# A change to a kernel

A Trainium2 kernel in raw Bass. Each change is traced through the code before it is run; then its result is given, and at the end why.

## The inputs

From the reference program:

~~~python
kernel_name = 'mk_gnn_preln_d4_gnn_r16_606a63'
~~~

The reference program's inputs, by name, type and shape:

~~~text
x: float32 [3125, 64]
src: int32 [100000]
dst: int32 [100000]
edge_type_8: int32 [100000]
edge_weight: float32 [100000]
edge_weight_n2: float32 [100000]
L0_gnn_W: float32 [64, 64]
L0_gnn_b: float32 [64]
L0_gnn_deg_coeff: float32 [2]
L0_gnn_coeff_param: float32 [3]
L0_gnn_scale_param: float32 [1]
L1_gnn_W_self: float32 [64, 64]
L1_gnn_b_self: float32 [64]
L1_gnn_W: float32 [8, 64, 64]
L1_gnn_att_src: float32 [8, 64]
L1_gnn_att_dst: float32 [8, 64]
L1_gnn_bias: float32 [8, 64]
L2_gnn_We1: float32 [128, 128]
L2_gnn_be1: float32 [128]
L2_gnn_We2: float32 [128, 1]
L2_gnn_be2: float32 [1]
L2_gnn_Wn1: float32 [192, 128]
L2_gnn_bn1: float32 [128]
L2_gnn_Wn2: float32 [128, 64]
L2_gnn_bn2: float32 [64]
L3_gnn_W_l: float32 [64, 256]
L3_gnn_b_l: float32 [256]
L3_gnn_W_r: float32 [64, 256]
L3_gnn_b_r: float32 [256]
L3_gnn_att: float32 [4, 64]
L3_gnn_bias_gat: float32 [64]
L3_gnn_gamma1: float32 [64]
L3_gnn_beta1: float32 [64]
L3_gnn_W1: float32 [64, 256]
L3_gnn_b1: float32 [256]
L3_gnn_W2: float32 [256, 64]
L3_gnn_b2: float32 [64]
L3_gnn_gamma2: float32 [64]
L3_gnn_beta2: float32 [64]
~~~

## The kernel

This version passes the check below. Parts that the changes do not touch are left out, as marked.

~~~python
from contextlib import ExitStack
import concourse.bass as bass
from concourse import mybir
ALU = mybir.AluOpType
ACT = mybir.ActivationFunctionType
AX = mybir.AxisListType
F32 = mybir.dt.float32
I32 = mybir.dt.int32
BF16 = mybir.dt.bfloat16
P = 128
N = 3125
NT = 25
NP = P * NT
# ... lines 14 to 16 left out
T = 784
EP = P * T
# ... lines 19 to 21 left out
D = 64
R = 8
H = 4
# ... lines 25 to 27 left out
NB = 5
NBATCH = NT // NB
BC = NB * P
# ... lines 31 to 33 left out
W = 7 * K
GW, NW = W // K, T // W
PB = 112
PIECES = T // PB
# ... lines 38 to 57 left out
        self.engine, self.count = engine, {}
    def done(self, instruction, semaphore):
        self.count[semaphore.name] = self.count.get(semaphore.name, 0) + 1
        instruction.then_inc(semaphore, 1)
        self.engine.wait_ge(semaphore, self.count[semaphore.name])
class Beats:
    def __init__(self, engine, semaphore, each):
        self.engine, self.semaphore, self.each, self.g, self.k = engine, semaphore, each, 0, each
# ... lines 66 to 71 left out
    def wait(self, back=0):
# ... lines 73 to 75 left out
    def done(self, instruction):
        self.add(instruction)
        self.wait()
# ... lines 79 to 84 left out
def quads(engine, body, apart=0):
# ... lines 86 to 102 left out
def gnn_program(nc, x, src, dst, etype, adj_v, deg_v, w0, b0, deg_coeff, coeff_param, scale_param,
# ... lines 104 to 106 left out
    with ExitStack() as ctx:
        def sb(name, shape, dt=F32):
            return ctx.enter_context(nc.sbuf_tensor(name, shape, dt))
        def sem(name):
            return ctx.enter_context(nc.semaphore(name))
        def dram(name, shape):
            return nc.dram_tensor(name, shape, F32).ap()
        tab0, tab1 = dram("tab0", [NP, D]), dram("tab1", [NP * R, D])
        weights0 = dram("weights0", [CELLS + EP, 1])
        tab2, tab3 = dram("tab2", [NP, W2]), dram("tab3", [NP, W3])
        put1 = dram("put1", [EP + NP, 2 * R])
        put2, put3 = dram("put2", [EP + NP, HID]), dram("put3", [EP + NP, W3])
        rows1, rows2, rows3 = dram("rows1", [NP, 2 * R]), dram("rows2", [NP, HID]), dram("rows3", [NP, W3])
        spill1, spill3 = dram("spill1", [EP, D]), dram("spill3", [EP, HD])
# ... lines 121 to 126 stand in the diff
        base = base_sb[:, 0:T]
        etypef = sb("etypef", [P, T])
        ns = sb("ns", [P, T])
# ... lines 130 to 133 left out
        score_sb = sb("score", [P, NP])
        hst_c = score_sb[:, 0:NB * D].rearrange("p (j c) -> p j c", c=D)
        hT_c = score_sb[:, NB * D:NB * D + BC].rearrange("p (j n) -> p j n", n=P)
        score = score_sb[:, 0:H * T].rearrange("p (h t) -> p h t", t=T)
        dst0, piece_dst, due = sb("dst0", [P, 1], I32), sb("piece_dst", [P, PIECES], I32), sb("due", [1, P], I32)
# ... lines 139 to 145 stand in the diff
        xn, hn, agg = (sb(n, [P, NT, D]) for n in ("xn", "hn", "agg"))
        lnv = sb("lnv", [P, 4, NT])
        per_dst, limit, rnv = sb("per_dst", [P, TILES]), sb("limit", [P, TILES]), sb("rnv", [P, 2, TILES])
# ... lines 149 to 152 left out
        zero = sb("zero", [P, K * W3 // 2])
        iota_row = sb("iota_row", [P, NT * R])
        piece_row = sb("piece_row", [P, PIECES])
# ... lines 156 to 159 left out
        tails, heads, cin = sb("tails", [P, R]), sb("heads", [P, R]), sb("cin", [P, P])
# ... lines 161 to 173 left out
        lowest = sb("lowest", [P, D])
        arena = sb("arena", [P, AREA])
        psum = ctx.enter_context(nc.psum_tensor("psum", [P, 8, 512], F32))
        def area(at, *shape):
            n = 1
            for s in shape:
                n *= s
            assert at + n <= AREA
            v = arena[:, at:at + n]
            if len(shape) == 2:
                v = v.rearrange("p (a b) -> p a b", b=shape[1])
            if len(shape) == 3:
                v = v.rearrange("p (a b c) -> p a b c", b=shape[1], c=shape[2])
            return v
# ... lines 188 to 197 left out
        row, row_at, row_loads, at = {}, {}, [], 0
        for name, width, source in names:
# ... lines 200 to 203 left out
        def over(ap, *shape):
            return ap.to_broadcast(list(shape))
        dext = area(0, T + 2)
# ... lines 207 to 209 left out
        tmpa, tmpb, srcf = area(3200, T), area(4000, T + 1), area(4800, T)
# ... lines 211 to 227 left out
        signed = area(16896, 2, NP // 4)
        wh = area(18496, NT, D)
        wh_unit = area(20096, TILES, D)
        squares = area(0, NP)[0:D, :]
        unit_squares = area(22200, TILES, D)
        hn_all = hn[:, :, :].rearrange("p i c -> p (i c)")
        piece_rows = hn_all[:, 0:PIECES * P].rearrange("p (w a c) -> p w a c", a=2, c=D)
        total0 = agg[:, :, :].rearrange("p i c -> p (i c)")
        g1, ds = quad(25200, D), area(12600, T, 2 * R)
# ... lines 237 to 246 left out
        src_place = agg_all[:, 500:500 + T // 2].bitcast(BF16)
        ident_b = agg_all[:, 900:964].bitcast(BF16)
# ... lines 249 to 254 stand in the diff
        red1 = area(4700, NB, D)
        tb2 = area(0, NB, W2)
# ... lines 257 to 259 left out
        agg2 = area(17100, NT, 2 * D)
        mst2, mT2, hidT2 = area(20300, NB, 2 * D), area(21000, BC), area(21700, BC)
# ... lines 262 to 264 left out
        pr3, rs3, zl3 = area(17100, K, HD), area(19200, K, H), area(19300, K, H)
        f3, spare3, late3 = area(19400, H, T), area(22600, T), area(23400, T)
# ... lines 267 to 272 left out
        zero0_out, zero_out, zero3_out = sem("zero0_out"), sem("zero_out"), sem("zero3_out")
# ... lines 274 to 282 left out
        kept = [sem(f"kept{s}") for s in range(4)]
        states_out = [sem(f"states_out{s}") for s in range(4)]
# ... lines 285 to 291 stand in the diff
        result_out = sem("result_out")
        padded, zeroed, consts = sem("padded"), sem("zeroed"), sem("consts")
        vec, turns = sem("vec"), sem("turns")
        plus_in, plus_out = sem("plus_in"), sem("plus_out")
        hot, counted, tallied, indices = (sem(n) for n in ("hot", "counted", "tallied", "indices"))
# ... lines 297 to 299 left out
        mixed_a, taken_a = sem("mixed_a"), sem("taken_a")
        staged_m, hidden, hidden_up, lifted_m, turned_m = sem("staged_m"), sem("hidden"), sem("hidden_up"), sem("lifted_m"), sem("turned_m")
# ... lines 302 to 312 left out
        made1, filled1, weights_set = sem("made1"), sem("filled1"), sem("weights_set")
# ... lines 314 to 318 left out
        resets, state_rows = sem("resets"), sem("state_rows")
        ended = sem("ended")
# ... lines 321 to 327 stand in the diff
        def groups_at(s):
            return (NG - s + 3) // 4
# ... lines 330 to 345 left out
        def parts(s):
# ... lines 347 to 351 left out
        def batches_ahead(engine, prepare, body, early=False, finish=None):
# ... lines 353 to 365 left out
        by_node = "(p i) c -> p i c"
        by_edge = "(p t) c -> p t c"
        def group_rows(table, g, groups=1):
            return table[0:EP, :].rearrange(by_edge, t=T)[:, bass.ds(g * K, groups * K), :]
        def states_before(n, s):
            return groups_at(s) * (n if s % 2 == 0 else min(n, 2))
        def clear(engine, table, count, width, semaphore):
            engine.dma_start(table.rearrange("p (n w) -> p n w", w=width),
                             over(zero[:, 0:width].unsqueeze(1), P, count, width)).then_inc(semaphore, 16)
        def clear_columns(engine, table, at, columns, parts, semaphore):
            engine.dma_start(table[0:EP, :].rearrange(by_edge, t=T)[:, bass.ds(at, columns), :].rearrange("p t c -> p (t c)").rearrange("p (n w) -> p n w", n=parts),
                             over(zero[:, 0:columns * table.shape[1] // parts].unsqueeze(1), P, parts, columns * table.shape[1] // parts)).then_inc(semaphore, 16)
# ... lines 378 to 381 left out
        def last_block_load(engine, tile, array):
# ... lines 383 to 386 left out
            engine.dma_start(tile[rest:rest + 1, (PIECES - 1) * P:(PIECES - 1) * P + E % P], array[whole + rest * P:E].unsqueeze(0)).then_inc(blocks_in, 16)
        block = ctx.enter_context(nc.Block())
        @block.sync
        def _(sp):
# ... lines 391 to 395 left out
            with nc.allow_non_contiguous_dma(reason="the last edge of each early window"):
                sp.dma_start(ends_w[0:1, :], dst[W * P - 1:EARLY * W * P:W * P].unsqueeze(0)).then_inc(ends_in, 16)
            def edge_load(tile, array):
                for lo, hi in ((0, SPREAD), (SPREAD, P - 1)):
                    sp.dma_start(tile[lo:hi, 0:T], array[lo * T:hi * T].rearrange("(p t) -> p t", t=T)).then_inc(edges_in, 16)
                sp.dma_start(tile[P - 1:P, 0:EL], array[EP - T:E].unsqueeze(0)).then_inc(edges_in, 16)
            def edge_loads():
                sp.wait_ge(padded, 8)
                edge_load(ints[:, 1:T + 1], dst)
                with nc.allow_non_contiguous_dma(reason="one neighbour of each partition's edges"):
                    sp.dma_start(ints[1:P, 0:1], dst[T - 1::T].unsqueeze(1)).then_inc(edges_in, 16)
                    sp.dma_start(ints[0:P - 1, T + 1:T + 2], dst[T::T].unsqueeze(1)).then_inc(edges_in, 16)
# ... lines 408 to 433 left out
            for at, tile in enumerate(ORDER):
# ... lines 435 to 442 left out
                elif tile < NT:
                    last = sp.value_load(due[0:1, tile * 5 + 4:tile * 5 + 5], min_val=16 * K, max_val=NW * 16 * K)
                else:
                    last = (tile - NT + 1) * (PB // W) * 16 * K
                if tile not in LATE:
                    for u in range(GW):
                        sp.wait_ge(added[u], last)
                sp.dma_start(cells[:, at % 3, :], weights0[0:CELLS, :].rearrange("(r n) c -> r (n c)", n=NP)[tile * P:tile * P + P, :]
# ... lines 451 to 457 left out
            sp.dma_start(rows1.rearrange(by_node, i=NT), dn1).then_inc(rows_out, 16)
# ... lines 459 to 461 left out
            sp.dma_start(ds, put1[0:EP, :].rearrange(by_edge, t=T)).then_inc(ds_in, 16)
            def spill1a(g, s, use):
                sp.wait_ge(got[s], use * 16 * K + 16 * K)
                sp.dma_start(group_rows(spill1, g), g1[:, s, :, :]).then_inc(kept[s], 16)
            def load1a(g, s, uses):
                if late(g, 4):
                    ring_load("1a", g, s, (got[s], uses[0] * 16 * K))
# ... lines 469 to 474 stand in the diff
                sp.sem_inc(turns, 1)
                sp.dma_start(tab2.rearrange(by_node, i=NT)[:, bass.ds(b * NB, NB), :], tb2).then_inc(tab_out, 16)
                at = bass.ds(b * NB, NB)
                sp.dma_start(rows2.rearrange(by_node, i=NT)[:, at, :], bn_rows[:, at, :]).then_inc(rows_out, 16)
# ... lines 479 to 490 left out
                sp.dma_start(rows[:, s, :, :], group_rows(put_rows, g)).then_inc(loaded[s], 16)
            def load2(g, s, uses):
# ... lines 493 to 498 stand in the diff
                sp.sem_inc(turns, 1)
                sp.dma_start(tab3.rearrange(by_node, i=NT)[:, bass.ds(b * NB, NB), :], tb3[:, bass.ds(b * NB, NB), :]).then_inc(tab_out, 16)
                at = bass.ds(b * NB, NB)
                sp.dma_start(rows3.rearrange(by_node, i=NT)[:, at, :], xr_rows[:, at, :]).then_inc(rows_out, 16)
# ... lines 503 to 511 left out
                    sp.wait_ge(made3b, g - 3)
                sp.dma_start(gc3[:, s, :, :], group_rows(spill3, g)).then_inc(loaded[s], 16)
            for s in range(4):
# ... lines 515 to 520 stand in the diff
            sp.wait_ge(result_out, 32)
        @block.gpsimd
        def _(pool):
            tally = Tally(pool)
            tally.done(pool.memset(ones[:, :], 1.0), consts)
            tally.done(pool.memset(ident[:, :], 0.0), consts)
            tally.done(pool.affine_select(out=ident[:, :], in_=ident[:, :], compare_op=ALU.not_equal, fill=1.0, base=0,
                                          pattern=[[-1, P]], channel_multiplier=1), consts)
            tally.done(pool.affine_select(out=lower[:, :], in_=ones[:, :], compare_op=ALU.is_gt, fill=0.0, base=0,
                                          pattern=[[-1, P]], channel_multiplier=1), consts)
            tally.done(pool.affine_select(out=upper[:, :], in_=ones[:, :], compare_op=ALU.is_gt, fill=0.0, base=0,
                                          pattern=[[1, P]], channel_multiplier=-1), consts)
            tally.done(pool.affine_select(out=valid[:, :], in_=ones[:, :], compare_op=ALU.is_ge, fill=0.0, base=NV - 1,
                                          pattern=[[0, P]], channel_multiplier=-1), consts)
            tally.done(pool.iota(iota_row[:, :], pattern=[[1, NT * R]], base=0, channel_multiplier=0,
                                 allow_small_or_imprecise_dtypes=True), consts)
            tally.done(pool.iota(piece_row[:, :], pattern=[[P, PIECES]], base=NP, channel_multiplier=1,
                                 allow_small_or_imprecise_dtypes=True), consts)
            tally.done(pool.iota(trash, pattern=[[1, T]], base=CELLS, channel_multiplier=T,
                                 allow_small_or_imprecise_dtypes=True), consts)
            tally.done(pool.iota(node_trash[:, :], pattern=[[1, NT]], base=EP, channel_multiplier=NT,
                                 allow_small_or_imprecise_dtypes=True), consts)
            for full in (hT_full, wrel_full, we1_full, wlr_full, wa_full, wla_full):
                tally.done(pool.memset(full[D:P, :, :], 0.0), consts)
            for full in (wself_full, wn1h_full, wf1_full):
                tally.done(pool.memset(full[D:P, :], 0.0), consts)
            tally.done(pool.memset(hT_full[D:D + 1, :, :], 1.0), consts)
            def ready(*waits):
                for semaphore, value in waits:
                    need(pool, semaphore, value)
                pool.sem_inc(turns, 1)
            def put(n, table, rows, batch=None):
                for i in range(NT) if batch is None else range(batch * NB, batch * NB + NB):
                    pool.indirect_dma_start(out=table[:, :], out_offset=bass.IndirectOffsetOnAxis(ap=zidx[:, i:i + 1], axis=0),
                                            in_=rows[:, i, :], in_offset=None).then_inc(put_out, 16)
            def hold(n, table, rows, index=dst0[:, 0:1]):
                pool.indirect_dma_start(out=rows, out_offset=None, in_=table[:, :],
                                        in_offset=bass.IndirectOffsetOnAxis(ap=index, axis=0)).then_inc(hold_in, 16)
            def gather(n, table, rows, word, h):
                for k in range(K):
# ... lines 561 to 573 stand in the diff
                                            in_offset=bass.IndirectOffsetOnAxis(ap=index[:, i:i + 1], axis=0)).then_inc(landed[i // NB], 16)
            def collect(n, table, index, rows, before=None):
                for i in range(NT):
                    if before is not None and i and i % NB == 0:
                        ready((agg_in, 16 * (before + i)))
                    pool.indirect_dma_start(out=rows[:, i, :], out_offset=None, in_=table[:, :],
                                            in_offset=bass.IndirectOffsetOnAxis(ap=index[:, i:i + 1], axis=0)).then_inc(agg_in, 16)
            def add0(w):
                if w:
                    ready((apart, w * 2 + 2 * GW + 2))
                for u in range(GW):
                    if w == 0:
                        ready((apart, u * 2 + 3))
                    if w:
                        ready((added[u], w * 16 * K))
                    g = w * GW + u
                    for k in range(K):
                        pool.indirect_dma_start(out=weights0[:, :], out_offset=bass.IndirectOffsetOnAxis(ap=words0[:, g, k:k + 1], axis=0),
                                                in_=words0f[:, g, K + k:K + k + 1], in_offset=None).then_inc(added[u], 16)
            pool.wait_ge(fill_due_set, 1)
            for w in range(NW):
                if w < EARLY:
                    last = pool.value_load(fill_due[0:1, w:w + 1], min_val=3, max_val=NT + 2)
                    pool.wait_ge(zero0_out, last)
# ... lines 598 to 600 left out
                if w == 5:
                    ready((tab_out, 16))
                    for piece in range(PIECES):
                        hold(0, tab0, wh_unit[:, NT + piece, :], piece_dst[:, piece:piece + 1])
            for b in range(NBATCH):
                ready((taken, 5 + b + 1), *(((zero_out, 16 * ZEROS),) if b == 0 else ()))
                put(1, put1, dn1, b)
            ready((rows_out, 16 * 1))
            hold(1, rows1, dinit1)
            ready((tab_out, 16 * (1 + 1 * NBATCH)))
            def gather1(g, s, uses):
                ready((ring_in[s], uses[0] * 16 + 16), *(((kept[s], uses[0] * 16),) if late(g, 4) else ()))
                gather("1a", tab1, g1, M_REL, s)
# ... lines 614 to 621 stand in the diff
                put(2, put2, bn_rows, b)
            ready((rows_out, 16 * (1 + NBATCH)), (tab_out, 16 * (1 + 2 * NBATCH)), (put_out, 16 * 2 * NT))
            hold(2, rows2, hold2)
            def gather2(g, s, uses):
                ready((ring_in[s], (uses[0] + past("2", s)) * 16 + 16),
# ... lines 627 to 633 stand in the diff
                put(3, put3, xr_rows, b)
            ready((rows_out, 16 * (1 + 2 * NBATCH)), (tab_out, 16 * (1 + 3 * NBATCH)), (put_out, 16 * 3 * NT))
            hold(3, rows3, hold3)
            def gather3(g, s, uses):
                ready((ring_in[s], (uses[0] + past("3a", s)) * 16 + 16),
# ... lines 639 to 642 left out
            def messages3(g, s, uses):
                ready((loaded[s], uses[0] * 16 + 16 * (1 + after(3, s))), *(((heads3, g - 1),) if late(g, 2) else ()))
                for k in range(KD, K):
                    message = pool.tensor_tensor(y3[:, s % 2, k, :].rearrange("p (h c) -> p h c", c=D),
                                                 gc3[:, s, k, 0:HD].rearrange("p (h c) -> p h c", c=D),
# ... lines 648 to 654 stand in the diff
        def _(act):
            block_load(act, deg_b, deg_v)
# ... lines 657 to 668 left out
            act.activation(sc[:, 4:7], sc[:, 4:7], ACT.Exp).then_inc(plus_out, 1)
            act.wait_ge(zeroed, 2)
# ... lines 671 to 676 stand in the diff
            act.dma_start(xn[0:NV, :, :], x.rearrange(by_node, i=NT)).then_inc(x_in, 16)
            for tile, array in ((w0_sb[:, 0, :], w0), (w0_sb[:, 1, :], w0), (wself_sb[:, :], w_self), (wn1m_sb[0:D, :], wn1[D:2 * D, :]), (wn1m_sb[D:2 * D, :], wn1[0:D, :]), (wn1h_sb[:, :], wn1[2 * D:, :]),
# ... lines 679 to 687 left out
            with nc.allow_non_contiguous_dma(reason="bias columns"):
                act.dma_start(colb[:, 0:1], bn1.unsqueeze(1)).then_inc(params_in, 16)
                act.dma_start(colb[:, 1:3], b_f1.rearrange("(a p) -> p a", a=2)).then_inc(params_in, 16)
                for half in range(2):
                    act.dma_start(colb[half * D:(half + 1) * D, 3:4], b0.unsqueeze(1)).then_inc(params_in, 16)
# ... lines 693 to 695 left out
            def deviation_of(use, b):
                act.wait_ge(root_in, use + 1)
# ... lines 698 to 711 left out
            act.dma_start(tab0.rearrange(by_node, i=NT), wh).then_inc(tab_out, 16)
            act.wait_ge(norms_up, 1)
            act.activation(per_src, bank(0, 7)[:, 0:NP], ACT.Sqrt).then_inc(norm_out, 1)
# ... lines 715 to 745 left out
            act.dma_start(betas[0:EP, :].rearrange(by_edge, t=T), ds).then_inc(beta_out, 16)
# ... lines 747 to 752 left out
            def messages1(g, s, use, again):
# ... lines 754 to 756 left out
                else:
                    act.wait_ge(loaded[s], use * 16 + 16)
                if again:
                    act.wait_ge(filled1, (g - 3) * K + 1)
                    act.wait_ge(states_out[s], use * 16)
# ... lines 762 to 764 left out
            def keep1c(g, s):
                act.wait_ge(filled1, g * K + K)
                act.dma_start(group_rows(state1, g), y1[:, s, :, :]).then_inc(states_out[s], 16)
# ... lines 768 to 782 left out
            def keep_states(use, work, run, table, rows, g, s, uses):
# ... lines 784 to 787 left out
                act.dma_start(group_rows(table, g, 2), rows[:, s:s + 2, :, :].rearrange("p a k d -> p (a k) d")).then_inc(states_out[s], 16)
            def pass_sums(use, work, run, reset, table, rows):
                def marks_and_states(g, s, uses):
# ... lines 791 to 795 left out
                    act.activation(reset[:, s:s + 2, :, 1:K], over(marks.unsqueeze(2), P, 2, D, K - 1), ACT.Copy).then_inc(resets, 1)
                    if late(g, 2):
                        keep_states(use, work, run, table, rows, g - 2, (s - 2) % 4, before_of(g, s, uses, 2))
                act.wait_ge(weights_set, use + 1)
# ... lines 800 to 814 left out
            def keep2(g, s):
                act.wait_ge(scan2, g * 2 * K + 2 * K)
                act.dma_start(group_rows(state2, g), st2[:, s % 2, :, :]).then_inc(states_out[s], 16)
# ... lines 818 to 883 left out
        def _(pe):
            pe.wait_ge(consts, 8)
            def turn_blocks(first, last, use):
                for n, rows in ((0, keyt), (1, baset)):
                    pe.wait_ge(blocks_set, use * 2 + n + 1)
# ... lines 889 to 928 left out
            def mix(s, b, main, narrow=None, cut=True):
                pe.wait_ge(lifted, 5 * s + b + 1)
                def product(j, at, rhs):
                    width = rhs.shape[1]
# ... lines 933 to 943 left out
            def carry(use, tail, width):
                pe.wait_ge(c_tail, use + 1)
                pe.transpose(bank(0)[0:width, 0:P], tail, ident[:, :]).then_inc(c_turn, 1)
                pe.wait_ge(c_scan, use + 1)
                pe.transpose(bank(1)[:, 0:width], cT[0:width, 1:P + 1] if use in BACKWARD else cT[0:width, 0:P],
                             ident[0:width, 0:width]).then_inc(c_back, 1)
# ... lines 950 to 983 left out
            pe.wait_ge(indices, 1)
# ... lines 985 to 1092 left out
            def turn2(b):
                turn_from(place(4, b), hst)
                pe.wait_ge(staged_m, b + 1)
# ... lines 1096 to 1185 left out
        def _(dve):
            tally = Tally(dve)
            def step(instruction):
                tally.done(instruction, vec)
            def spread(ap, *shape):
                return ap.to_broadcast(list(shape))
            dve.memset(zero[:, :], 0.0).then_inc(zeroed, 1)
# ... lines 1193 to 1198 left out
            dve.memset(lowest[:, :], -BIG).then_inc(zeroed, 1)
            dve.memset(xn[:, :, :], 0.0).then_inc(padded, 1)
# ... lines 1201 to 1233 left out
            def columns(tile, n, use, *ranges):
                dve.wait_ge(columns_up, use * 2 + n + 1)
# ... lines 1236 to 1267 left out
            def take_gains(u, h):
                dve.wait_ge(gained, u + 1)
                dve.tensor_reduce(gain[:, bass.ds(u * 4, 4)], bank(2 + h)[:, 0:12].rearrange("p (k a) -> p k a", a=3), AX.X, ALU.add).then_inc(taken0, 1)
            def merge(first, batch, groups, units_done):
# ... lines 1272 to 1276 left out
                dve.tensor_tensor(words0[:, groups, 0:K], by_group(key[:, batch]), by_group(later[:, batch]), ALU.subtract).then_inc(apart, 1)
# ... lines 1278 to 1301 left out
            with dve.Fori(1, NW) as w:
                merge_window(w)
            dve.wait_ge(edges_in, 16 * 11)
            step(dve.tensor_copy(dext, ints))
            mid = dext[:, 1:T + 1]
            step(dve.tensor_tensor(ns[:, :], mid, dext[:, 0:T], ALU.is_equal))
            step(dve.tensor_tensor(nl[:, :], mid, dext[:, 2:T + 2], ALU.is_equal))
            step(dve.tensor_scalar(neg[:, :], ns[:, :], -1.0, BIG, ALU.add, ALU.mult))
            step(dve.tensor_scalar(neg_last[:, :], nl[:, :], -1.0, BIG, ALU.add, ALU.mult))
            tally.done(dve.tensor_reduce(flags[:, 0:1], ns[:, :], AX.X, ALU.min), to_spread)
            tally.done(dve.tensor_reduce(flags[:, 1:2], nl[:, :], AX.X, ALU.min), to_spread)
# ... lines 1313 to 1321 stand in the diff
            step(dve.tensor_copy(meta[:, :, M_SRC:M_SRC + K], by_group(srci)))
            step(dve.scalar_tensor_tensor(out=tmpa, in0=srcf, scalar=float(R), in1=etypef[:, :], op0=ALU.mult, op1=ALU.add))
            step(dve.tensor_copy(meta[:, :, M_REL:M_REL + K], by_group(tmpa)))
            softplus(par[:, 5:6], sc[:, 1:2], sc[:, 2:3], 2)
            step(dve.tensor_reduce(sc[:, 3:4], par[:, 2:5], AX.X, ALU.max))
            step(dve.tensor_scalar(sc[:, 4:7], par[:, 2:5], sc[:, 3:4], None, ALU.subtract))
            dve.sem_inc(plus_in, 1)
            dve.wait_ge(plus_out, 5)
            step(dve.tensor_reduce(sc[:, 7:8], sc[:, 4:7], AX.X, ALU.add))
# ... lines 1331 to 1335 left out
            def node_place(node, place, column):
                step(dve.tensor_scalar(place, node, 1.0 / NT, -(NT - 1) / 2 / NT, ALU.mult, ALU.add))
                step(dve.tensor_scalar(place, place, ROUND, -ROUND, ALU.add, ALU.add))
                step(dve.scalar_tensor_tensor(out=column, in0=place, scalar=-float(NT), in1=node, op0=ALU.mult, op1=ALU.add))
            node_place(mid, pn, im)
            def norm_relu(n):
                col = [lnv[:, k, :] for k in range(4)]
                step(dve.tensor_reduce(col[0], xn[:, :, :], AX.X, ALU.add))
# ... lines 1344 to 1352 left out
            def norm_batch(use, b, squares_of=None):
# ... lines 1354 to 1362 left out
                dve.wait_ge(root_out, use + 1)
# ... lines 1364 to 1377 left out
            def nodes0(b):
# ... lines 1379 to 1381 left out
                dve.tensor_tensor(wh[:, bass.ds(b * NB, NB), :], bank(0)[:, 0:NB * D].rearrange("p (j c) -> p j c", c=D),
                                  spread(row["b0"].unsqueeze(1), P, NB, D), ALU.add).then_inc(taken, 1)
# ... lines 1384 to 1399 left out
            def one_hot(i, h, first):
# ... lines 1401 to 1403 left out
                for hots, place, width in ((hot_p, pn, P), (hot_i, im, NT)):
                    dve.tensor_tensor(hots[:, h * K:h * K + K, :], spread(ladder[:, 0:width].unsqueeze(1), P, K, width),
                                      spread(place[:, bass.ds(g * K, K)].unsqueeze(2), P, K, width), ALU.is_equal).then_inc(hot, 1)
# ... lines 1407 to 1410 left out
            tally.done(dve.tensor_tensor_scan(cum, ones[:, 0:NT], deg, 0.0, ALU.mult, ALU.add), to_spread)
            dve.wait_ge(spread_up, 1)
            step(dve.tensor_scalar(end, cum, bank(1)[:, 0:1], None, ALU.add))
            step(dve.tensor_tensor(first_edge, end, deg, ALU.subtract))
            step(dve.tensor_scalar(has, deg, 0.0, None, ALU.is_gt))
            step(dve.tensor_tensor(at, first_edge, node_trash[:, :], ALU.subtract))
# ... lines 1417 to 1428 stand in the diff
            tally.done(dve.tensor_scalar(hneg_row[:, :], nhs_row[:, :], -1.0, BIG, ALU.add, ALU.mult), flags_read)
            def mark(marks, g, k):
# ... lines 1431 to 1439 left out
            ends, group, rounds = cT[0:1, 0:P], cin[0:1, :], open_sum[0:1, :]
# ... lines 1441 to 1449 left out
            tally.done(dve.tensor_scalar(due[:, :], ends, 16.0 * K, 16.0 * K, ALU.mult, ALU.add), due_set)
# ... lines 1451 to 1504 left out
            dve.tensor_scalar(total0.rearrange("d (c n) -> d c n", c=4), psum[:, 0:4, 0:NP // 8], 1.0, None, ALU.mult).then_inc(sums_taken, 1)
# ... lines 1506 to 1587 left out
            def over_partitions(use, source, width, op):
# ... lines 1589 to 1595 left out
                dve.wait_ge(c_turn, use + 1)
# ... lines 1597 to 1602 left out
                dve.wait_ge(c_back, use + 1)
# ... lines 1604 to 1658 left out
            tally.done(dve.tensor_tensor(alpha1, alpha1, tmp, ALU.mult), weights_set)
            def sum_in(beats, run, values, g, s):
                beats.group(g)
                beats.wait()
                before = zero[:, 0:D] if isinstance(g, int) and g == 0 else run[:, (s - 1) % 4, :, K - 1]
                beats.add(dve.scalar_tensor_tensor(out=values[:, :, 0], in0=before, scalar=mark(ns, g, 0), in1=values[:, :, 0],
                                                   op0=ALU.mult, op1=ALU.add))
            def sum_up(use, beats, run, reset, values, g, s, uses):
# ... lines 1667 to 1674 left out
            def sum1(g, s, uses):
                dve.wait_ge(made1, g + 1)
                for k in range(K):
                    fill(fills1, y1, zero[:, 0:D], g, s, k)
# ... lines 1679 to 1687 stand in the diff
                at = bass.ds(b * NB, NB)
                dve.wait_ge(loops_in[b], 16 * NB)
                beats1n.done(dve.reciprocal(beta_n[:, at, 0:R], beta_n[:, at, 0:R]))
                beats1n.done(dve.tensor_tensor(beta_n[:, at, 0:R], beta_n[:, at, 0:R], beta_n[:, at, R:2 * R], ALU.mult))
                for lo, hi, done, used, base in parts(2):
                    n = hi - lo
                    dve.wait_ge(done, base + b + 1)
                    if lo:
                        dve.wait_ge(taken_a, 5 + b + 1)
                        beats1n.done(dve.tensor_tensor(xn[:, at, :], xn[:, at, :], product(5 * 512, NB * D, D), ALU.add))
                    beats1n.done(dve.tensor_tensor(prod1[:, lo:hi, :, :], bank(lo, n).rearrange("p (j r c) -> p j r c", r=R, c=D),
                                                   spread(beta_n[:, bass.ds(b * NB + lo, n), 0:R].unsqueeze(3), P, n, R, D), ALU.mult))
# ... lines 1700 to 1702 left out
                    own = xn[:, bass.ds(b * NB + lo, n), :]
                    dve.tensor_tensor(own, own, red1[:, lo:hi, :], ALU.add).then_inc(used, 1)
            stage(2, 0, hn)
            for b in range(NBATCH):
                if b < NBATCH - 1:
                    stage(2, b + 1, hn)
                nodes1b(b)
            dve.wait_ge(taken, 3 * NBATCH)
            beats2t = Beats(dve, node_vec[3], 4)
            def arrive1(b):
# ... lines 1713 to 1718 stand in the diff
                beats2t.group(b)
                dve.wait_ge(tab_out, b * 16 + 16 * (1 + 1 * NBATCH))
                beats2t.add(dve.tensor_scalar(tb2[:, :, HID:W2], hn[:, bass.ds(b * NB, NB), :], 1.0, None, ALU.mult))
# ... lines 1722 to 1750 left out
            def sum2(g, s, uses, k):
                h = s % 2
                if k == 0:
                    scans2.group(g)
                    dve.wait_ge(made2, g + 1)
                    if late(g, 2):
                        before = (s - 2) % 4
                        dve.wait_ge(states_out[before], (before_of(g, s, uses, 2)[0] + (1 + states_before(1, before))) * 16)
# ... lines 1759 to 1791 left out
            step(dve.tensor_tensor_scan(cT[D:2 * D, 1:P + 1], hneg_row[D:2 * D, :], bank(0)[D:2 * D, 0:P], -BIG, ALU.add, ALU.max))
            dve.sem_inc(c_scan, 1)
# ... lines 1794 to 1809 stand in the diff
            def nodes2b(b):
                beats2n.group(b)
                dve.wait_ge(mixed, 20 + b + 1)
                red = area(22400, NB, D)
                beats2n.done(dve.tensor_tensor(red, bank(3)[:, 0:NB * D].rearrange("p (j c) -> p j c", c=D),
                                               spread(row["bn2"].unsqueeze(1), P, NB, D), ALU.add))
                dve.tensor_tensor(xn[:, bass.ds(b * NB, NB), :], xn[:, bass.ds(b * NB, NB), :], red, ALU.add).then_inc(taken, 1)
                dve.wait_ge(taken, 20 + b + 1)
            def nodes3(b):
                at = bass.ds(b * NB, NB)
                for j in DVE3:
                    dve.wait_ge(mixed_a, 10 + NB * b + j + 1)
                    if j == 4:
                        linear = bank(3)[:, NB * D:NB * D + NB * 2 * H].rearrange("p (j a) -> p j a", a=2 * H)
                        dve.tensor_copy(tb3[:, at, HD:W3], linear[:, :, 0:H])
                        dve.tensor_copy(xr_rows[:, at, HD:W3], linear[:, :, H:2 * H])
# ... lines 1826 to 1832 left out
            for b in range(NBATCH):
# ... lines 1834 to 1837 left out
                dve.tensor_scalar(hst_c[:, :, :], hn[:, bass.ds(b * NB, NB), :], 1.0, None, ALU.mult).then_inc(staged, 1)
# ... lines 1839 to 1893 left out
            segment_totals(8, score, f3, H, "sum", ns[:, :], lambda: nl[:, :], spare3, lambda: first_last[:, :], ready=lambda r: dve.wait_ge(soft_exp, 3 + r + 1))
# ... lines 1895 to 1897 left out
            dve.sem_inc(ended, 1)
# ... lines 1899 to 1903 left out
            def edges3c(g, s, uses):
# ... lines 1905 to 1909 left out
                for k in range(KD):
                    makes3.add(dve.tensor_tensor(y3[:, s % 2, k, :].rearrange("p (h c) -> p h c", c=D),
                                                 gc3[:, s, k, 0:HD].rearrange("p (h c) -> p h c", c=D),
                                                 spread(score[:, :, bass.ds(g * K, K)][:, :, k:k + 1], P, H, D), ALU.mult))
# ... lines 1914 to 1918 left out
            for g in (NG - 2, NG - 1):
                dve.wait_ge(heads3, g + 1)
                sum_in(sums3, run3, sums_of(g), g, g % 4)
# ... lines 1922 to 1932 stand in the diff
                col = [bnv[:, k, :] for k in range(6)]
                def over_nodes(rows, use):
                    step(dve.tensor_reduce(col[0], rows.rearrange("p i c -> p c i"), AX.X, ALU.add))
                    dve.sem_inc(to_spread, 1)
                    dve.wait_ge(spread_up, 3 + use + 1)
                over_nodes(agg[:, :, :], 2 * n)
                step(dve.tensor_scalar(col[1], bank(0)[:, 0:D], 1.0 / N, None, ALU.mult))
                step(dve.tensor_tensor(agg[:, :, :], agg[:, :, :], spread(col[1].unsqueeze(1), P, NT, D), ALU.subtract))
# ... lines 1941 to 1947 left out
                step(dve.tensor_tensor(agg[:, :, :], agg[:, :, :], spread(col[4].unsqueeze(1), P, NT, D), ALU.mult))
                if beta:
                    step(dve.tensor_tensor(agg[:, :, :], agg[:, :, :], spread(row[beta].unsqueeze(1), P, NT, D), ALU.add))
# ... lines 1951 to 1981 left out
~~~

## The check

Each version is built for the chip and then run in the instruction-level simulator with its race detector on. The run must end, and the outputs must be finite and agree with the reference within bounds. A version can fail by a data race, a semaphore race, a deadlock, NaN or inf, wrong values, a read of memory that it has not written, or a refusal by the build. The simulator fills memory that was never written with NaN and refuses most reads of bytes that still belong to an earlier tile.

## Change 1, to the kernel above

~~~diff
--- before.py
+++ after.py
@@ -121,6 +121,7 @@
         state1, state2, state3 = (
             dram(f"state{n}", [EP + 1 + P, width]) for n, width in ((1, D), (2, 2 * D), (3, D)))
         betas = dram("betas", [EP + 1, 2 * R])
+        open1, open2, open3 = (dram(f"open{n}", [NP + P, width]) for n, width in ((1, D), (2, 2 * D), (3, D)))
         meta = sb("meta", [P, NG, M_W], I32)
         ring = sb("ring", [P, GW, M_W], I32)
         base_sb = sb("base", [P, NP // 4])
@@ -139,7 +140,7 @@
         ends_w, reach = sb("ends_w", [1, EARLY], I32), sb("reach", [1, EARLY])
         fill_due = sb("fill_due", [1, EARLY], I32)
         zidx, eidx = sb("zidx", [P, NT], I32), sb("eidx", [P, NT], I32)
-        open_end = sb("open_end", [P, 1], I32)
+        open_node = sb("open_node", [P, 1], I32)
         open_sum = sb("open_sum", [P, 2 * D])
         opened = sb("opened", [P, 4])
         nodev = sb("nodev", [P, 8, NT])
@@ -249,6 +250,7 @@
         src_column = base_sb[:, 0:T]
         picks = arena[:, 6300:6300 + 2 * 4 * P // 2].bitcast(BF16).rearrange("p (h k n) -> p h k n", k=4, n=P)
         sifted = area(7000, 8, NT * R)
+        more1, more2, more2m, more3 = (area(at, NT, D) for at in (13000, 26000, 14900, 19400))
         cg = area(0, NT, D)
         beta_n = area(10600, NT, 2 * R)
         prod1 = area(2000, NB * R, D).rearrange("p (j r) c -> p j r c", r=R)
@@ -285,7 +287,7 @@
         added = [sem(f"added{u}") for u in range(GW)]
         cells_in = [sem(f"cells_in{s}") for s in range(3)]
         ds_in, beta_out = sem("ds_in"), sem("beta_out")
-        open_moved = sem("open_moved")
+        open_moved, open_in = sem("open_moved"), sem("open_in")
         agg_in = sem("agg_in")
         loops_in, arrived = ([sem(f"{name}{b}") for b in range(NBATCH)] for name in ("loops_in", "arrived"))
         rows_up = sem("rows_up")
@@ -321,7 +323,7 @@
         soft_in, soft_exp = sem("soft_in"), sem("soft_exp")
         c_tail, c_turn, c_scan, c_back, c_in = (sem(n) for n in ("c_tail", "c_turn", "c_scan", "c_back", "c_in"))
         result_set = sem("result_set")
-        ZEROS = 7 + 2 * NW
+        ZEROS = 11 + 2 * NW
         def need(engine, semaphore, value):
             if not isinstance(value, int) or value > 0:
                 engine.wait_ge(semaphore, value)
@@ -469,6 +471,11 @@
                 if late(g, 3) and not last1(g - 3):
                     spill1a(g - 3, (s - 3) % 4, before_of(g, s, uses, 3)[0])
             quads(sp, load1a, apart=4)
+            def open_rows(n, *parts):
+                sp.wait_ge(open_moved, 16 * n)
+                for tile, rows in parts:
+                    sp.dma_start(tile, rows[0:NP, :].rearrange(by_node, i=NT)).then_inc(open_in, 16)
+            open_rows(1, (more1, open1[:, :]))
             def table2(b):
                 sp.wait_ge(taken, 15 + b + 1)
                 sp.wait_ge(rows_up, b + 1)
@@ -493,6 +500,7 @@
                 load_group("2", put2, z2, filled2, summed2, g, s, uses)
                 clear_columns(sp, put3, g * K, K, 2, zero3_out)
             quads(sp, load2)
+            open_rows(2, (more2, open2[:, 0:D]), (more2m, open2[:, D:2 * D]))
             def table3(b):
                 sp.wait_ge(taken_a, 10 + 3 * b + 3)
                 sp.wait_ge(rows_up, NBATCH + 2 * b + 2)
@@ -515,6 +523,7 @@
                 sp.wait_ge(kept[s], 16 * (2 * groups_at(s) - 1))
             sp.wait_ge(scored, NG)
             quads(sp, load3c)
+            open_rows(3, (more3, open3[:, :]))
             sp.wait_ge(result_set, 1)
             for lo, hi in ((0, SPREAD), (SPREAD, NV)):
                 sp.dma_start(out.rearrange(by_node, i=NT)[lo:hi, :, :], xn[lo:hi, :, :]).then_inc(result_out, 16)
@@ -561,13 +570,12 @@
                     pool.indirect_dma_start(out=rows[:, h, k, :], out_offset=None, in_=table[:, :],
                                             in_offset=bass.IndirectOffsetOnAxis(ap=ring[:, h, word + k:word + k + 1], axis=0)
                                             ).then_inc(got[h], 16)
-            def whole_segments(n, table, use, rows):
-                last = bass.IndirectOffsetOnAxis(ap=open_end[:, :], axis=0)
+            def open_segments(use, table, width):
+                ready((ended, use))
+                pool.indirect_dma_start(out=table[:, :], out_offset=bass.IndirectOffsetOnAxis(ap=open_node[:, :], axis=0),
+                                        in_=cin[:, 0:width], in_offset=None).then_inc(open_moved, 16)
+            def states_written(n):
                 ready(*((states_out[s], 16 * states_before(n, s)) for s in range(4)))
-                pool.indirect_dma_start(out=rows, out_offset=None, in_=table[:, :], in_offset=last).then_inc(open_moved, 16)
-                ready((ended, use))
-                pool.indirect_dma_start(out=table[:, :], out_offset=last, in_=rows, in_offset=None).then_inc(open_moved, 16)
-                ready((open_moved, 32 * n))
             def collect_batches(table, index, rows, landed, batches=range(NBATCH)):
                 for i in range(batches[0] * NB, batches[-1] * NB + NB):
                     pool.indirect_dma_start(out=rows[:, i, :], out_offset=None, in_=table[:, :],
@@ -614,8 +622,9 @@
             quads(pool, gather1)
             ready((beta_out, 16), (weights_set, 1))
             collect_batches(betas, eidx, beta_n, loops_in, range(0, 2))
-            whole_segments(1, state1, 1, open_sum[:, 0:D])
+            open_segments(1, open1, D)
             collect_batches(betas, eidx, beta_n, loops_in, range(2, NBATCH))
+            states_written(1)
             collect_batches(state1, eidx, agg, arrived)
             for b in range(NBATCH):
                 ready((rows_up, b + 1), (taken, 15 + b + 1))
@@ -627,7 +636,8 @@
                       *(((summed2, g - 3), (made2, g - 3)) if not isinstance(g, int) or g >= 4 else ()))
                 gather("2", tab2, g2, M_SRC, s)
             quads(pool, gather2)
-            whole_segments(2, state2, 2, open_sum[:, 0:2 * D])
+            open_segments(2, open2, 2 * D)
+            states_written(2)
             collect_batches(state2, eidx, agg2, arrived)
             for b in range(NBATCH):
                 ready((taken_a, 10 + 3 * b + 3), (rows_up, NBATCH + 2 * b + 2), *(((zero3_out, 16 * NG),) if b == 0 else ()))
@@ -648,7 +658,8 @@
                                                  over(score[:, :, bass.ds(g * K, K)][:, :, k:k + 1], P, H, D), ALU.mult)
                 message.then_inc(made3b, 1)
             quads(pool, messages3)
-            whole_segments(3, state3, 4, open_sum[:, 0:D])
+            open_segments(4, open3, D)
+            states_written(3)
             collect(3, state3, eidx, agg)
         PARAMS = 16 * (7 + 5 + len(row_loads) + 5)
         @block.scalar
@@ -671,6 +682,8 @@
             for table in (state1, state2, state3):
                 act.dma_start(table[EP:EP + P, :], zero[:, 0:table.shape[1]]).then_inc(zero_out, 16)
                 act.dma_start(table[EP + P:, :], zero[0:1, 0:table.shape[1]]).then_inc(zero_out, 16)
+            for rows, tile in ((open1[:, :], zero), (open2[:, 0:D], zero), (open2[:, D:2 * D], lowest), (open3[:, :], zero)):
+                act.dma_start(rows.rearrange("(p a) c -> p a c", p=P), over(tile[:, 0:D].unsqueeze(1), P, (NP + P) // P, D)).then_inc(zero_out, 16)
             act.wait_ge(consts, 1)
             act.dma_start(betas[EP:EP + 1, :], ones[0:1, 0:2 * R]).then_inc(zero_out, 16)
             act.wait_ge(padded, 9)
@@ -1313,9 +1326,11 @@
             step(dve.memset(tmpb[:, 0:1], 1.0))
             step(dve.tensor_tensor_scan(tmpb[:, 1:T + 1], nl[:, :], zero[:, 0:T], 1.0, ALU.mult, ALU.add))
             step(dve.tensor_tensor(first_last[:, :], tmpb[:, 0:T], tmpb[:, 1:T + 1], ALU.subtract))
-            step(dve.tensor_reduce(opened[:, 0:1], tmpb[:, 0:T], AX.X, ALU.add))
             step(dve.tensor_scalar(opened[:, 1:2], tmpb[:, T:T + 1], -1.0, 1.0, ALU.mult, ALU.add))
             step(dve.tensor_tensor(opened[:, 1:2], opened[:, 1:2], ns[:, 0:1], ALU.mult))
+            step(dve.tensor_tensor(opened[:, 2:3], dext[:, 1:2], piece_row[:, 0:1], ALU.subtract))
+            step(dve.tensor_tensor(opened[:, 2:3], opened[:, 2:3], opened[:, 1:2], ALU.mult))
+            step(dve.tensor_tensor(open_node[:, :], opened[:, 2:3], piece_row[:, 0:1], ALU.add))
             step(dve.tensor_copy(srcf, srci))
             step(dve.tensor_copy(etypef[:, :], typei))
             step(dve.tensor_copy(dst0[:, :], dext[:, 1:2]))
@@ -1417,12 +1432,7 @@
             step(dve.tensor_tensor(at, at, has, ALU.mult))
             step(dve.tensor_tensor(zidx[:, :], at, node_trash[:, :], ALU.add))
             step(dve.scalar_tensor_tensor(out=at, in0=end, scalar=-1.0 - EP, in1=has, op0=ALU.add, op1=ALU.mult))
-            step(dve.tensor_scalar(eidx[:, :], at, float(EP), None, ALU.add))
-            step(dve.tensor_scalar(opened[:, 2:3], piece_row[:, 0:1], float(T - 1), float(-NP * (T - 1) - EP - 2), ALU.mult, ALU.add))
-            step(dve.tensor_tensor(opened[:, 2:3], opened[:, 2:3], opened[:, 0:1], ALU.add))
-            step(dve.tensor_tensor(opened[:, 2:3], opened[:, 2:3], opened[:, 1:2], ALU.mult))
-            step(dve.tensor_scalar(opened[:, 3:4], piece_row[:, 0:1], float(EP + 1 - NP), None, ALU.add))
-            tally.done(dve.tensor_tensor(open_end[:, :], opened[:, 2:3], opened[:, 3:4], ALU.add), indices)
+            tally.done(dve.tensor_scalar(eidx[:, :], at, float(EP), None, ALU.add), indices)
             dve.wait_ge(spread_up, 3)
             tally.done(dve.tensor_copy(nhs_row[:, :], bank(2)[:, 0:P]), flags_read)
             tally.done(dve.tensor_copy(nhl_row[:, :], bank(2)[:, P:2 * P]), flags_read)
@@ -1679,9 +1689,9 @@
             quads(dve, sum1)
             dve.wait_ge(filled1, NG * K)
             over_partitions(4, y1, D, "sum")
-            dve.wait_ge(open_moved, 16)
-            step(dve.tensor_tensor(open_sum[:, 0:D], open_sum[:, 0:D], cin[:, 0:D], ALU.add))
             dve.sem_inc(ended, 1)
+            for s in range(4):
+                dve.wait_ge(states_out[s], 16 * states_before(1, s))
             beats1n = Beats(dve, node_vec[2], 11)
             def nodes1b(b):
                 beats1n.group(b)
@@ -1713,6 +1723,8 @@
                 at = bass.ds(b * NB, NB)
                 dve.wait_ge(arrived[b], 16 * NB)
                 step(dve.tensor_tensor(xn[:, at, :], xn[:, at, :], agg[:, at, :], ALU.add))
+                dve.wait_ge(open_in, 16)
+                step(dve.tensor_tensor(xn[:, at, :], xn[:, at, :], more1[:, at, :], ALU.add))
                 norm_batch(6 + b, b)
                 stage(3, b, hn)
             def nodes2(b):
@@ -1794,16 +1806,16 @@
             dve.wait_ge(c_back, 6)
             step(dve.tensor_copy(cin[:, :], bank(1)[:, 0:2 * D]))
             dve.sem_inc(c_in, 1)
-            dve.wait_ge(open_moved, 48)
-            step(dve.tensor_tensor(open_sum[:, 0:D], open_sum[:, 0:D], cin[:, 0:D], ALU.add))
-            step(dve.tensor_tensor(open_sum[:, D:2 * D], open_sum[:, D:2 * D], cin[:, D:2 * D], ALU.max))
             dve.sem_inc(ended, 1)
             step(dve.tensor_tensor(xn[:, :, :], xn[:, :, :], hn[:, :, :], ALU.add))
             beats2n = Beats(dve, node_vec[4], 1)
             def stage2(b):
                 dve.wait_ge(arrived[b], 2 * 16 * NB)
                 need(dve, turned_m, b)
-                dve.tensor_scalar(mst2, agg2[:, bass.ds(b * NB, NB), :], 1.0, None, ALU.mult).then_inc(staged_m, 1)
+                dve.wait_ge(open_in, 48)
+                at = bass.ds(b * NB, NB)
+                dve.tensor_tensor(mst2[:, :, 0:D], agg2[:, at, 0:D], more2[:, at, :], ALU.add)
+                dve.tensor_tensor(mst2[:, :, D:2 * D], agg2[:, at, D:2 * D], more2m[:, at, :], ALU.max).then_inc(staged_m, 1)
                 if b:
                     dve.wait_ge(turned, place(4, b - 1) + 1)
                 dve.tensor_scalar(hst[:, :, :], hn[:, bass.ds(b * NB, NB), :], 1.0, None, ALU.mult).then_inc(staged, 1)
@@ -1922,11 +1934,11 @@
                 sum_up(1, sums3, run3, reset3, sums_of(g), g, g % 4, (g // 4, g // 2))
             dve.wait_ge(work3c, NG * 2)
             over_partitions(10, run3, D, "sum")
-            dve.wait_ge(open_moved, 80)
-            step(dve.tensor_tensor(open_sum[:, 0:D], open_sum[:, 0:D], cin[:, 0:D], ALU.add))
             dve.sem_inc(ended, 1)
             step(dve.tensor_tensor(hn[:, :, :], hn[:, :, :], spread(row["bias_gat"].unsqueeze(1), P, NT, D), ALU.add))
             step(dve.tensor_tensor(xn[:, :, :], xn[:, :, :], spread(row["beta2"].unsqueeze(1), P, NT, D), ALU.add))
+            dve.wait_ge(open_in, 64)
+            step(dve.scalar_tensor_tensor(out=hn[:, :, :], in0=more3, scalar=1.0 / H, in1=hn[:, :, :], op0=ALU.mult, op1=ALU.add))
             dve.wait_ge(agg_in, 16 * NT)
             step(dve.scalar_tensor_tensor(out=agg[:, :, :], in0=agg[:, :, :], scalar=1.0 / H, in1=hn[:, :, :], op0=ALU.mult, op1=ALU.add))
             def batch_norm(n, gamma, beta):
~~~

### Trace

**Step 1. Inventory.**
- New DRAM tables open1/2/3, [3328, 64/128/64]. open_end is replaced by open_node, [P,1] I32.
- Arena views more1 [13000,14600), more2 [26000,27600), more2m [14900,16500), more3 [19400,21000), in words.
- New semaphore open_in. ZEROS goes from 7 to 11 + 2·NW.
- sp gains open_rows(1), (2), (3) after load1a, load2 and load3c.
- pool: whole_segments becomes open_segments (scatter cin) plus states_written.
- act fills the three tables with four DMAs.
- dve: new index arithmetic, old formulas removed. The open_sum additions become additions of more1, more2/more2m and more3.

**Step 2. Constants.** note: pr3 occupies 17100 + K·256 and must end by 19200, so K is at most 8; K = 8 is taken (with W = 56, GW = 7, NW = 14). NP = 3200 and (NP+P)//P = 26, so `rows.rearrange("(p a) c -> p a c", p=P)` covers 3328 rows exactly. Four fill DMAs match the rise of ZEROS by four. `put(1, ...)` waits for `zero_out, 16 * ZEROS` at b = 0, and this precedes every scatter into an open table in pool order. The fills have landed by then.

**Step 3. Is `lowest` written before act's fill reads it?** act waits for `zeroed, 2`. The printed increments are the memset of zero (1) and `dve.memset(lowest[:, :], -BIG).then_inc(zeroed, 1)`. Lines 1193 to 1198 are left out. With only the printed increments, 2 is the lowest memset, and DVE is strict FIFO. The printed lines close this; an unseen increment cannot be judged.

**Step 4. Index values.** piece_row column 0 is NP + p. opened[1] = (1 − tmpb[T])·ns[0], which is 1 when the first segment came from an earlier partition and ends in this one. open_node = (dst0 − (NP+p))·flag + NP + p, giving the node, or trash row 3200..3327. A segment ends in only one partition, so real targets are unique, and trash rows are unique too. If a segment fills the partition and ends at its last edge, nl[T−1] = 0 makes the flag 1, as required. All values are small exact fp32 integers, written to I32 as open_end was.

**Step 5. piece_row is now read earlier on dve.** It is the seventh consts increment. pe starts with `pe.wait_ge(consts, 8)`, and dve's merge work before this point waits for pe results (`gained`, `columns_up`). The iota is complete through that chain. dext is written by a step before.

**Step 6. indices.** The eidx write is now the tallied one and still increments indices once, so `pe.wait_ge(indices, 1)` keeps its meaning. open_node is waited through vec earlier on dve, and pool reads it after ended.

**Step 7. Stage 1 protocol.** dve increments ended to 1, pool scatters cin[:,0:64], open_moved becomes 16, sp loads more1, and open_in becomes 16. arrive1 waits for 16. Does anything circular arise? sp has finished load1a, and pool reaches the scatter after beta_out. dve needs nothing later from sp before `ended`. The chain is acyclic on printed lines.

**Step 8. Stages 2 and 3.** open_moved 32 follows ended 2; two loads raise open_in from 16 to 48, and dve waits for 48, the full sum of both. Stage 3 has ended 4, open_moved 48, one load, open_in 64. Each later increment follows dve's previous wait through ended, so no partial completion of a later DMA can meet an earlier value.

**Step 9. Is cin overwritten while the scatter reads it?** Before stage 2's carry dve has waited for open_in 16, behind open_moved 16. Before stage 3's carries it has waited for 48. After the last scatter it waits for 64. Earlier use of cin as `group` is long over.

**Step 10. Removed waits.** The old dve wait on open_moved 16 also implied that the state1 writes had finished. The four new `dve.wait_ge(states_out[s], 16 * states_before(1, s))` replace it before nodes1b. On the printed lines, dve in stage 2 changes only xn before `arrived[b]`, which follows states_written(2). In stage 3 it changes hn and xn, then waits for agg_in, which follows states_written(3). All node gathers on pool still come after states_written.

**Step 11. Do the sp loads hit live arena bytes?** They wait for ended but not for states_out.
- more1 lies in ds [12600,25144); beta_out is awaited by pool before the scatter, so the DMA reading ds has landed. prod1 [2000,4560), red1 from 4700, and beta_n [10600,11000) are clear.
- more2m ends at 16500, below agg2 at 17100. more2 starts above red [22400,22720). The places of st2, tb3, y1 and run3 are left out; an overlap there cannot be decided.
- more3 lies in f3 [19400,22536). f3's segment totals precede the edges3c work and ended 4. It misses zl3 [19300,19332) and spare3 at 22600.
- The assert needs AREA ≥ 27600; g1 alone reaches 27248. AREA is not printed.

**Step 12. stage2's two writes.** The first tensor_tensor into mst2[:, :, 0:D] has no increment; the second increments staged_m. The columns are disjoint and VectorE is strict FIFO, so the second's completion covers the first. The WAR is guarded by `need(dve, turned_m, b)`. All operands are SBUF tensors starting at partition 0.

**Step 13. Values.** Formerly the end row was replaced by state + carry; now the row keeps its partial and the carry is added at the same node. `"(p i) c -> p i c"` matches xn's layout. Nodes without a carry get +0, or max with −BIG, which leaves 0 for an isolated node. Stage 3 adds more3/H to hn, then agg/H, equal to the old sum divided by H. The scatter widths 64, 128 and 64 equal the table widths.

**Step 14. Weighing.** No certain fault was found. The riskiest new accesses are the sp loads into more1, more2 and more2m, issued while the last state DMAs may still run. For the visible buffers, the beta_out wait and the printed offsets close them; the hidden offsets leave some risk of a race. The forecast is that the version passes.

Verdict before the run: it passes the check (chance of passing: 77 in 100).

### Result

The version passed the check. It also gave the right result on a Trainium2 chip.

## Why change 1 passed

A near version failed with a data race:

~~~text
RaceCondition: Single-core race (core 0)
WRITE(arena) without proper synchronization with prior op READ(arena) that updates states_out0 to 400, but this WRITE only waited on states_out0 >= 384. The prior op is SDMA packets on HWDGE queue of Activation (qActDynamicHW) engines 0,1,2,3,4,5,6,7,8,9,10,11,12,13,14,15 (#250 on engine 0).
Prior Instruction I-6891 : ACT DMACopy wait:S[filled1]>=776 out=[dt.float32@state1_set+49152:[[50176, 128], [1, 512]]] in=[dt.float32@arena_set+2200:[[27780, 128], [1, 512]]] queue=qActDynamicHW mode=Copy oob_is_err=True cce_op=AluOpType.bypass single_packet=False ant_dge_precooked=True  update:S[states_out0]+=16
[cut]
~~~

From that version to this one:

~~~diff
--- before.py
+++ after.py
@@ -1691,4 +1691,6 @@
             over_partitions(4, y1, D, "sum")
             dve.sem_inc(ended, 1)
+            for s in range(4):
+                dve.wait_ge(states_out[s], 16 * states_before(1, s))
             beats1n = Beats(dve, node_vec[2], 11)
             def nodes1b(b):
~~~

The fragile place is DVE's reuse of arena words after stage 1. ACT's `keep1c` sends `y1[:, s, :, :]` to `state1` by DMA, and completion raises `states_out[s]`. In the near version a later arena write had only `states_out0 >= 384` behind it. The printed part of the message does not name its engine, but the waits that cure it are on DVE. The last slot-0 store, which raises the semaphore to 400, could still be reading.

The message fits group 96: `filled1>=776` is 97·8, and the state offset 49152 is 96·8·64. Its arena source starts at word 2200 and runs 512 words. `prod1` covers [2000,4560), so `beats1n.done(dve.tensor_tensor(prod1[:, lo:hi, :, :], ...` is the likely writer; the message does not name it.

Before the change, `dve.wait_ge(open_moved, 16)` protected this. Pool issued that gather only after `ready` on all four `states_out`. The new scatter follows `ended` alone, so the cover went with the block.

`dve.wait_ge(states_out[s], 16 * states_before(1, s))` restores it: 400, 400, 384, 384. The deciding rule is in the message: a compute write over bytes that a DMA reads must wait for that DMA's completion. The Trainium skill's page "DMA: Bandwidth & Descriptors" likewise makes the full semaphore increment the sign that a DMA has finished. The result reports a correct chip run for this version; no chip run of the near version is shown.

The trace in hindsight. The forecast was right. Step 10 decided it: it saw that `open_moved` 16 implied finished `state1` writes and that the four `states_out` waits replace it. It did not name the bytes at stake, `y1` under `prod1`.

Step 5 is false in its count: "It is the seventh consts increment." Counting ones, two for ident, lower, upper, valid and `iota_row`, it is the eighth. `pe.wait_ge(consts, 8)` therefore covers it. The last sentence of step 10 is too wide: the `betas` gathers through `eidx` come before `states_written(1)`, and of the gathers through `eidx` only those from the state tables come after it.

Step 14 ranked the sp loads as riskiest, while the near run broke at an arena write that the added DVE waits cured. Steps 3, 5 and 11 leaned on left-out lines, and step 2 inferred K. The pass settles the hidden arena overlaps for the checker, and the message's arena row of 27780 words clears the 27600 that `more2` needs.

To carry over. When a change removes a semaphore wait along with the operation it served, list what that wait implied through other engines, and check that each later compute write over a buffer being read by a DMA is still behind a wait that implies that DMA's last increment.
